# A change to a kernel

A Trainium2 kernel in raw Bass. Each change is traced through the code before it is run; then its result is given, and at the end why.

## The inputs

The reference program's inputs, by name, type and shape:

~~~text
L0_attn_x: float32 [8, 512, 128]
L0_attn_Q_w: float32 [16, 128, 64]
L0_attn_Q_b: float32 [16, 64]
L0_attn_K_w: float32 [16, 128, 64]
L0_attn_K_b: float32 [16, 64]
L0_attn_V_w: float32 [16, 128, 64]
L0_attn_V_b: float32 [16, 64]
L0_attn_O_w: float32 [16, 64, 128]
L0_attn_O_b: float32 [128]
L0_ffn_Wg: float32 [4, 128, 4]
L0_ffn_bg: float32 [4, 4]
L0_ffn_W1: float32 [4, 128, 512]
L0_ffn_b1: float32 [4, 512]
L0_ffn_W2: float32 [4, 512, 128]
L0_ffn_b2: float32 [4, 128]
L0_c: float32 [8, 128]
L0_wmod: float32 [128, 768]
~~~

## The kernel

This version passes the check below. Parts that the changes do not touch are left out, as marked.

~~~python
from contextlib import ExitStack
import concourse.bass as bass
from concourse import mybir
from concourse.alu_op_type import AluOpType as ALU
ACT = mybir.ActivationFunctionType
F32 = mybir.dt.float32
F32R = mybir.dt.float32r
AX_X = mybir.AxisListType.X
P = 128
EPS = 1e-5
NEG = -1.0e30
BIG = 3.0e38
def adaln_block(nc, ins, out):
    x_d, qw_d, qb_d, kw_d, kb_d, vw_d, vb_d, ow_d, ob_d, wg_d, bg_d, w1_d, b1_d, w2_d, b2_d, c_d, wmod_d = ins
    B, S, D = x_d.shape
    H, _, DH = qw_d.shape
    R, _, E = wg_d.shape
    F = w1_d.shape[2]
    TILES = S // P
    PAIRS = H // 2
    FC = F // P
    SCALE = float(DH) ** -0.5
    assert D == P and DH == 64 and S == 512 and TILES == 4 and H == 16 and E == 4
    P_OFF = [P * (i * (i + 1) // 2) for i in range(TILES + 1)]
    P_COLS = P_OFF[TILES]
# ... lines 26 to 29 left out
    BLOCKS = 2 * MOVED * P
# ... lines 31 to 33 left out
        [("q", 4, 0), ("k", 4, 0), ("v", 5, 0)],
        [("q", 5, 0), ("k", 5, 0), ("v", 6, 0)],
        [("q", 6, 0), ("k", 6, 0), ("v", 7, 0)],
        [("q", 7, 0), ("k", 7, 0)],
        [("q", 0, 1), ("k", 0, 1), ("v", 0, 1), ("v", 1, 1)],
        [("q", 1, 1), ("k", 1, 1), ("v", 2, 1)],
    ]
# ... lines 41 to 50 stand in the diff
    PLACE = {0: (0, 3 * P), 1: (5, 0), 2: (0, 0), 3: (2, 0)}
    def there(b):
        return not isinstance(b, int) or 0 <= b < B
    with ExitStack() as whole:
        def sb(ctx, name, shape, dt=F32):
            return ctx.enter_context(nc.sbuf_tensor(name, shape, dt))
        def sem(name):
            return whole.enter_context(nc.semaphore(name))
# ... lines 59 to 64 left out
        biasT = sb(whole, "biasT", [P, 48])
# ... lines 66 to 70 left out
        QB, KB, B1, B2, OB = 0, PAIRS, 2 * PAIRS, 2 * PAIRS + NB1, 2 * PAIRS + NB1 + E
        VB = OB + 1
        NROWS = VB + PAIRS
        earlier = sb(whole, "earlier", [P, E, E])
        ps = [whole.enter_context(nc.psum_tensor(f"bank{i}", [P, 512], F32)) for i in range(8)]
        dve_waited = sem("dve_waited")
# ... lines 77 to 85 left out
        w_hi = {"wo": sb(whole, "wo_hi", [P, H * DH], F32R)}
        w_lo = {"wo": sb(whole, "wo_lo", [P, H * DH], F32R)}
        norm2 = sb(whole, "norm2", [P, TILES * D])
        gated = sb(whole, "gated", [P, S])
        att = [sb(whole, f"att{i}", [P, S]) for i in range(2)]
# ... lines 91 to 97 left out
        with ExitStack() as ctx:
            for n in ("wq", "wk", "wv"):
                w_hi[n] = sb(ctx, n + "_hi", [P, H * DH], F32R)
                w_lo[n] = sb(ctx, n + "_lo", [P, H * DH], F32R)
            v_sb = [sb(ctx, f"v_sb{i}", [P, TILES, H // 2 * DH]) for i in range(2)]
            prob = sb(ctx, "prob", [P, 4, P_COLS])
# ... lines 104 to 106 left out
            blocks = sb(ctx, "blocks", [P, BLOCKS])
            q_sb = [sb(ctx, f"q_sb{i}", [P, S]) for i in range(2)]
            k_sb = [sb(ctx, f"k_sb{i}", [P, S]) for i in range(2)]
            h_f = gated
            h_hi = sb(ctx, "h_hi", [P, S], F32R)
            h_lo = sb(ctx, "h_lo", [P, S], F32R)
            norm1 = sb(ctx, "norm1", [P, TILES * D])
            mask = sb(ctx, "mask", [P, S])
# ... lines 115 to 120 stand in the diff
            rstd1 = sb(ctx, "rstd1", [P, TILES])
            raw = {n: prob[:, i, 0:H * DH] for i, n in enumerate(w_names)}
            wmod_raw = cur_all[:, 0:6 * D]
            c_sb = cur_all[0:B, 1024:1024 + D]
            c_act = cur_all[0:B, 1152:1152 + D]
            c_tanh = cur_all[0:B, 1280:1280 + D]
            siluT = cur_all[:, 1408:1408 + B]
            rows = cur_all[0:NROWS, 1536:1536 + P]
# ... lines 129 to 143 left out
        sp_waited = sem("sp_waited")
        blocks_in = sem("blocks_in")
        blocks_dram = nc.dram_tensor("prob_blocks", (2, P, BLOCKS), F32, kind="Internal").ap()
        pe_item = {n: sem("pe_" + n) for n in ("q", "k", "v", "h", "h2")}
        pe_s = sem("pe_s")
        pe_t = sem("pe_t")
        pe_pv = sem("pe_pv")
        pe_o = sem("pe_o")
        pe_yt = sem("pe_yt")
# ... lines 153 to 160 stand in the diff
        dve_y = sem("dve_y")
        dve_x1 = sem("dve_x1")
        dve_bn1 = sem("dve_bn1")
        dve_bn2 = sem("dve_bn2")
        dve_ve1 = sem("dve_ve1")
        dve_ve2 = sem("dve_ve2")
# ... lines 167 to 173 stand in the diff
        pool_rstd2 = sem("pool_rstd2")
        def after(eng, s, n):
            if not isinstance(n, int) or n > 0:
                eng.wait_ge(s, n)
        def nth(kind, index, b):
            per_row = {"q": PAIRS, "k": PAIRS, "v": 2 * TILES, "h": 1, "h2": 1}[kind]
            return b * per_row + index + 1
        def items(b, s, part):
            return [(kind, index, b + rel) for kind, index, rel in ITEMS[s] if there(b + rel) and (kind == "v") == (part == 1)]
        def bank_of(kind, index):
            return {"q": 0, "k": 1, "v": 3 if index == 1 else 2, "h": 3, "h2": 3}[kind]
        def scored(b, s):
            return (b, s + 1) if s + 1 < PAIRS else (b + 1, 0)
        def weighted(b, s):
            return (b, s - 1) if s else (b - 1, PAIRS - 1)
# ... lines 189 to 193 left out
        def tile_count(b, pair, i, h):
            return (b * PAIRS + pair) * 8 + TILE_ORDER.index(i) * 2 + h
# ... lines 196 to 251 left out
        cw_dram = nc.dram_tensor("expert_weights", (ROWS, E, S), F32, kind="Internal").ap()
# ... lines 253 to 270 left out
        def _(sp):
            sp.dma_start(c_sb, c_d).then_inc(ld_c, 16)
            xv = x_d.rearrange("b (t p) d -> p (b t) d", p=P)
            xs = x_sb[:, :].rearrange("p (n d) -> p n d", d=D)
            sp.dma_start(xs[:, 0:TILES, :], xv[:, 0:TILES, :]).then_inc(ld_x[0], 16)
            def load_weights(n, d):
                sp.dma_start(raw[n].rearrange("p (h d) -> p h d", d=DH), d.rearrange("h m d -> m h d")).then_inc(ld_w[n], 16)
            load_weights("wq", qw_d)
            load_weights("wk", kw_d)
            sp.dma_start(rows[QB:QB + PAIRS, :], qb_d.rearrange("(n two) d -> n (two d)", two=2)).then_inc(ld_bias, 16)
            sp.dma_start(rows[KB:KB + PAIRS, :], kb_d.rearrange("(n two) d -> n (two d)", two=2)).then_inc(ld_bias, 16)
            sp.dma_start(rows[B1:B1 + NB1, :], b1_d.rearrange("e (c f) -> (e c) f", f=P)).then_inc(ld_bias, 16)
            sp.dma_start(rows[B2:B2 + E, :], b2_d).then_inc(ld_bias, 16)
            sp.dma_start(rows[OB:OB + 1, :], ob_d.rearrange("(a m) -> a m", a=1)).then_inc(ld_bias, 16)
            sp.dma_start(rows[VB:VB + PAIRS, :], vb_d.rearrange("(n two) d -> n (two d)", two=2)).then_inc(ld_bias, 16)
            load_weights("wv", vw_d)
            sp.dma_start(raw["wo"].rearrange("p (n m) -> p n m", m=D),
                         ow_d.rearrange("(n two) d m -> (two d) n m", two=2)).then_inc(ld_w["wo"], 16)
            sp.dma_start(xs[:, TILES:, :], xv[:, TILES:, :]).then_inc(ld_x[1], 16)
            def load_experts(s):
                if s == 0:
                    sp.dma_start(w1_raw[:, :].rearrange("p (e f) -> p e f", e=E), w1_d.rearrange("e h f -> h e f")).then_inc(ld_ffn, 16)
                if s == 1:
                    sp.dma_start(w2_raw[:, :].rearrange("p (e c h) -> p e c h", e=E, c=FC),
                                 w2_d.rearrange("e (c p) h -> p e c h", p=P)).then_inc(ld_ffn, 16)
                if s == 2:
                    sp.dma_start(wg_sb[:, :].rearrange("p (r e) -> p r e", r=R), wg_d.rearrange("r h e -> h r e")).then_inc(ld_ffn, 16)
                if s == 3:
                    for t in range(TILES):
                        sp.dma_start(bg_sb[:, :, t, :], bg_d.partition_broadcast(P)).then_inc(ld_ffn, 16)
            def blocks_step(b, s):
                sp.wait_ge(dve_blocks, (b * PAIRS + s) * 2 + 2)
# ... lines 303 to 314 stand in the diff
            with sp.Fori(1, B) as b:
                for s in range(PAIRS):
                    blocks_step(b, s)
            out_v = out.rearrange("b (t p) d -> b p t d", p=P)
            def spread(k, q):
                sp.wait_ge(dve_gate, (q * ROWS + k) * GATE + GATE)
                for g in range(TILES):
                    sp.dma_start(cw_dram[k].rearrange("e (g t x) -> g t e x", g=TILES, x=32)[g],
                                 cwT[k][32 * g:32 * g + TILES * E, :]).then_inc(cw_out, 16)
                sp.wait_ge(cw_out, (q * ROWS + k) * (16 * TILES) + 16 * TILES)
                for e in range(E):
                    sp.dma_start(cwb[k][:, e, :], cw_dram[k, e].partition_broadcast(P)).then_inc(cw_in[k][e], 16)
            def store(k, pb):
                row = pb * ROWS + k
                sp.wait_ge(dve_res, row + 1)
                sp.dma_start(out_v[bass.ds(row, 1)].rearrange("b p t d -> p (b t) d"),
# ... lines 331 to 338 left out
            loops(sp, body)
            for half in range(2):
                sp.wait_ge(dve_res, B + half)
                sp.dma_start(out_v[B - 1, :, 2 * half:2 * half + 2, :],
                             x_sb[:, (B - 1) * S + half * HALF:(B - 1) * S + (half + 1) * HALF].rearrange("p (t d) -> p t d", d=D)
                             ).then_inc(stored, 16)
            sp.wait_ge(stored, 16 * (B + 1))
        @block.tensor
        def _(pe):
# ... lines 348 to 359 left out
            def bank_read(bank, b, s):
                row, pair = scored(b, s)
                if there(row):
                    after(pe, dve_min, tile_count(row, pair, 0 if bank < 2 else 3, bank % 2) + 1)
            def item(b, s, kind, index, row):
                bank_read(bank_of(kind, index), b, s)
                bank = ps[bank_of(kind, index)]
                if kind in ("q", "k", "v") and index == 0 and isinstance(row, int) and row == 0:
                    pe.wait_ge(pool_wlo if kind == "v" else dve_wlo, 2 if kind == "k" else 1)
                if kind in ("q", "k"):
                    if kind == "q" and index == 0:
                        pe.wait_ge(pool_hlo, row + 1)
                    w = slice(index * P, (index + 1) * P)
                    name = "w" + kind
                    three(bank[:, :], w_hi[name][:, w], w_lo[name][:, w], h_hi[:, :], h_lo[:, :]).then_inc(pe_item[kind], 1)
                if kind == "v":
                    half, t = divmod(index, TILES)
                    tok, cols = slice(t * P, (t + 1) * P), slice(half * 512, (half + 1) * 512)
                    three(bank[:, :], h_hi[:, tok], h_lo[:, tok], w_hi["wv"][:, cols], w_lo["wv"][:, cols]).then_inc(pe_item[kind], 1)
            def scores(b, s, i):
# ... lines 380 to 386 stand in the diff
                    late = [index + rel * 2 * TILES for kind, index, rel in ITEMS[s - 1] if kind == "v"]
                    if late:
                        after(pe, act_item["v"], nth("v", late[-1], b - 1 if s == 0 else b))
                    if s == 5:
                        after(pe, dve_item["h2"], b)
                    if s == 6 and there(b + 1):
                        after(pe, dve_item["h"], b + 2)
                tok, keys = slice(i * P, (i + 1) * P), slice(0, (i + 1) * P)
                bank, col = PLACE[i]
                for h in range(2):
                    half = slice(DH * h, DH * (h + 1))
                    nc.tensor.matmul(ps[bank + h][:, col:col + (i + 1) * P], q_sb[pair % 2][half, tok], k_sb[pair % 2][half, keys],
# ... lines 399 to 403 left out
                start = (2 * pair + h) % 4 * PT_COLS + PT_OFF[j] - PT_OFF[2]
                return pt[:, start:start + S - j * P]
            def values(b, s):
                row, pair = weighted(b, s)
                if pair % (PAIRS // 2) == 0:
                    after(pe, act_item["v"], nth("v", TILES * (pair * 2 // PAIRS) + TILES - 1, row))
# ... lines 410 to 416 stand in the diff
                for j in range(TILES):
                    for h in range(2):
                        head = pair * 2 + h
                        v = slice(head % (H // 2) * DH, (head % (H // 2) + 1) * DH)
                        last = nc.tensor.matmul(ps[4][h * DH:(h + 1) * DH, j * P:S], v_sb[head * 2 // H][:, j, v],
                                                weights_of(pair, h, j),
                                                start=(j == 0), stop=(j == TILES - 1))
# ... lines 424 to 431 stand in the diff
                    after(pe, dve_pt, b * PAIRS + s)
                for z, (h, i, j) in enumerate(TURNED[4 * g:4 * g + 4]):
                    col = P_OFF[i] + j * P
                    last = nc.tensor.transpose(ps[4 + g][:, z * P:(z + 1) * P], prob[:, (2 * s + h) % 4, col:col + P], ident[:, :])
                last.then_inc(pe_t, 1)
            def project(b, pair):
                after(pe, pool_alo, b * PAIRS + pair + 1)
# ... lines 439 to 442 left out
                w = slice(pair * D, (pair + 1) * D)
                three(ps[7][:, :], w_hi["wo"][:, w], w_lo["wo"][:, w], att_hi[pair % 2][:, :], att_lo[pair % 2][:, :],
                      start=(pair == 0), stop=(pair == PAIRS - 1)).then_inc(pe_o, 1)
            def turn_gated(row):
                after(pe, dve_y, row + 1)
                for t in range(TILES):
                    tok = slice(t * P, (t + 1) * P)
                    last = nc.tensor.transpose(ps[7][:, tok], gated[:, tok], ident[:, :])
                last.then_inc(pe_yt, 1)
            def turn_normal(kind, row, bank):
                after(pe, dve_norm1 if kind == "h" else dve_norm2, row + 1)
                src = norm1 if kind == "h" else norm2
                for t in range(TILES):
                    tok = slice(t * P, (t + 1) * P)
                    last = nc.tensor.transpose(bank[:, tok], src[:, tok], ident[:, :])
                last.then_inc(pe_item[kind], 1)
            def step(b, s):
                for part, i in ORDER["pe"]:
                    if part == "scores" and there(scored(b, s)[0]):
                        scores(b, s, i)
                    if part == "turn" and there(b):
                        if s == 2 and i == 0 and there(b - 1):
                            turn_gated(b - 1)
                        turn(b, s, i)
                    if part == "values" and there(weighted(b, s)[0]):
                        values(b, s)
                    if part == "items":
                        for what in items(b, s, i):
                            item(b, s, *what)
                    if part == "project" and there(projected(b, s)[0]):
                        project(*projected(b, s))
                    if (part, i, s) == ("rows", 0, 4) and there(b - 1):
                        bank_read(3, b, s)
                        turn_normal("h2", b - 1, ps[3])
                    if (part, i, s) == ("rows", 1, 5) and there(b + 1):
# ... lines 478 to 481 left out
            nc.tensor.transpose(ps[4][:, 0:NROWS], rows, ident[0:NROWS, 0:NROWS]).then_inc(su_pe, 1)
# ... lines 483 to 501 left out
            def hidden(n, q):
                k, e = divmod(n, E)
                if isinstance(q, int) and q == 0 and k == 0:
                    pe.wait_ge(dve_clo, 1)
                    if e in ACT_SPLITS:
                        pe.wait_ge(ffn_dve_wlo, ACT_SPLITS.index(e) + 1)
                    else:
                        pe.wait_ge(ffn_pool_wlo, 2 * POOL_SPLITS.index(e) + 1)
                for c in range(FC):
                    after(pe, dve_lo, q * (UNITS * FC) + (n - 1) * FC + c + 1)
                    w = slice(c * P, (c + 1) * P)
# ... lines 513 to 515 left out
            def expert(n, q):
                e = n % E
                after(pe, dve_share, q * UNITS + n - 1)
                if isinstance(q, int) and q == 0 and n < E:
                    if e in ACT_SPLITS:
                        pe.wait_ge(ffn_dve_wlo, len(ACT_SPLITS) + ACT_SPLITS.index(e) + 1)
                    else:
                        pe.wait_ge(ffn_pool_wlo, 2 * POOL_SPLITS.index(e) + 2)
# ... lines 524 to 530 left out
            def finish(k, pb):
                pe.wait_ge(dve_fin, pb * ROWS + k + 1)
                after(pe, dve_res, pb * ROWS + k)
                for t in range(TILES):
                    tok = slice(t * P, (t + 1) * P)
                    last = nc.tensor.transpose(ps[7][:, tok], fin[k][:, tok], ident[:, :])
                last.then_inc(pe_fin, 1)
            def body(pb, r, q, first, last):
                opening = first and not there(pb - 1)
# ... lines 540 to 546 stand in the diff
                    if last and n == LAST:
                        finish(0, pb)
                    if n == E - 1:
                        gate(1, r, q)
                    if n == LAST and not final:
                        gate(0, 0 if last else r + 1, q + 1)
                    hidden(n, q)
# ... lines 554 to 561 left out
                    if opening and n == 4:
                        turn_normal("h2", B - 1, ps[7])
# ... lines 564 to 568 left out
            for half in range(2):
                y, cols = ps[5 + half][:, 0:HALF], slice(half * HALF, (half + 1) * HALF)
# ... lines 571 to 576 left out
            for half in range(2):
                pe.wait_ge(dve_fin, B + half)
                for t in range(2):
                    tok = slice((2 * half + t) * P, (2 * half + t + 1) * P)
# ... lines 581 to 583 left out
        def _(act):
# ... lines 585 to 587 left out
            def split(name):
                act.wait_ge(ld_w[name], 16)
                nc.scalar.copy(w_hi[name][:, :], raw[name]).then_inc(su_whi, 1)
            split("wq")
            split("wk")
            def item(kind, index, row):
                bank = ps[bank_of(kind, index)]
                if kind == "q":
# ... lines 596 to 601 stand in the diff
                    nc.scalar.copy(v_sb[half][:, t, :], bank[:, :]).then_inc(act_item["v"], 1)
            def normed(row):
                act.wait_ge(dve_item["h"], row + 1)
                nc.scalar.copy(h_hi[:, :], h_f[:, :]).then_inc(act_item["h"], 1)
            def exps(b, pair, i):
                w = slice(P_OFF[i], P_OFF[i + 1])
                for h in range(2):
                    head = 2 * pair + h
                    after(act, dve_min, tile_count(b, pair, i, h) + 1)
                    if isinstance(b, int) and b == 0 and pair < 2 and i == TILE_ORDER[0]:
# ... lines 612 to 622 stand in the diff
            def step(b, s):
                for part, i in ORDER["act"]:
                    if part == "scores" and there(scored(b, s)[0]):
                        exps(*scored(b, s), i)
                    if part == "rows" and s == H_SLOT and there(b + 1):
# ... lines 628 to 635 stand in the diff
            normed(0)
            split("wv")
            split("wo")
            act.wait_ge(su_dve, 7)
            for s in (6, 7):
                step(-1, s)
            for s in range(PAIRS):
# ... lines 643 to 656 left out
            def gelu(n, q, c):
                act.wait_ge(pe_hid, q * (UNITS * FC) + n * FC + c + 1)
                b1 = B1 + (n % E) * FC + c
                nc.scalar.activation(ps[c][:, :], ps[c][:, :], ACT.Gelu_apprx_tanh,
                                     bias=biasT[:, b1:b1 + 1]).then_inc(act_hid, 1)
# ... lines 662 to 667 left out
            def load(k, pb):
                if there(pb - 1):
                    act.wait_ge(dve_fin, (pb - 1) * ROWS + k + 1)
                else:
                    act.wait_ge(dve_item["h2"], k + 1)
                act.sem_inc(act_waited, 1)
                nc.scalar.copy(cur[k][:, :], cur_all[:, bass.ds((pb * ROWS + k) * S, S)]).then_inc(act_cur, 1)
            def bring(k, pb):
                act.wait_ge(pool_clo, pb * (R * ROWS) if k else (pb - 1) * (R * ROWS) + 1)
                act.sem_inc(act_waited, 1)
                nc.scalar.copy(upcoming[:, :], cur_all[:, bass.ds((pb * ROWS + k) * S, S)]).then_inc(act_next, 1)
            def body(pb, r, q, first, last):
                for n in range(UNITS):
# ... lines 681 to 689 left out
                    high(n, q, 3)
                    if first and n == 0 and there(pb - 1):
                        bring(1, pb)
                    if last and n == 4 and not isinstance(pb, int):
                        bring(0, pb + 1)
                    if first and n == 2 and there(pb - 1):
                        load(1, pb)
                    if last and n == 6 and not isinstance(pb, int):
                        load(0, pb + 1)
            load(0, 0)
            nc.scalar.copy(cur_hi[0][:, :], cur_all[:, 0:S]).then_inc(act_chi, 1)
            act.wait_ge(ld_ffn, 16 * (3 + TILES))
            for e in ACT_SPLITS:
                nc.scalar.copy(w1_hi[:, e, :], w1_raw[:, e * F:(e + 1) * F]).then_inc(ffn_act_whi, 1)
            for e in ACT_SPLITS:
                w = slice(e * FC * D, (e + 1) * FC * D)
                nc.scalar.copy(w2_hi[:, e, :, :], w2_raw[:, w].rearrange("p (c d) -> p c d", d=D)).then_inc(ffn_act_whi, 1)
            load(1, 0)
            loops(act, body)
        @block.vector
# ... lines 710 to 719 stand in the diff
                nc.vector.tensor_scalar(h_f[:, :], ps[bank_of("h", 0)][:, :], modT[:, 1, bass.ds(row, 1)], modT[:, 0, bass.ds(row, 1)],
                                        ALU.mult, ALU.add).then_inc(dve_item["h"], 1)
            def minima(b, pair, i):
                w = (i + 1) * P
                bank, col = PLACE[i]
                for h in range(2):
                    after(dve, pe_s, tile_count(b, pair, 0 if i == 2 else i, h) + 1)
                    dve.sem_inc(dve_waited, 1)
                    nc.vector.tensor_tensor_reduce(neg_s[i][:, h, :], ps[bank + h][:, col:col + w], mask[:, S - w:S],
                                                   -SCALE, BIG, ALU.add, ALU.min, negmax[:, h, i:i + 1]).then_inc(dve_min, 1)
            def turned(b, s, g):
                after(dve, pe_t, (b * PAIRS + s) * 2 + g + 1)
                dve.sem_inc(dve_waited, 1)
# ... lines 733 to 739 stand in the diff
                turned_to = blocks[:, :].rearrange("p (j h t x) -> p h t j x", j=4, h=2, t=MOVED)
                for i in TILE_ORDER[2 * n:2 * n + 2]:
                    keys = min(2, i + 1)
                    last = nc.vector.transpose(turned_to[:, :, i:i + 3 * keys - 2:3, :, :],
                                               prob[:, 2 * s % 4:2 * s % 4 + 2, P_OFF[i]:P_OFF[i] + keys * P]
                                               .rearrange("p h (t j x) -> p h t j x", t=keys, j=4))
                last.then_inc(dve_blocks, 1)
            def inverse(b, pair, n):
# ... lines 748 to 753 stand in the diff
                for t in range(TILES):
                    last = nc.vector.bn_stats(stats[:, t, :], x_sb[:, bass.ds(row * S + t * D, D)])
                last.then_inc(s_bn, 1)
                after(dve, s_bn, row * 2 + 1)
                dve.sem_inc(dve_waited, 1)
                for t in range(TILES):
# ... lines 760 to 762 left out
                nc.vector.tensor_scalar(ve[:, :], mv[:, :, 1], EPS, None, ALU.add).then_inc(s_ve, 1)
            def normalise(row, norm, mv, rstd, s_rstd, s_norm):
                after(dve, s_rstd, row + 1)
                for t in range(TILES):
                    last = nc.vector.tensor_scalar(norm[:, t * D:(t + 1) * D], x_sb[:, bass.ds(row * S + t * D, D)],
                                                   mv[:, t, 0:1], rstd[:, t:t + 1], ALU.subtract, ALU.mult)
                last.then_inc(s_norm, 1)
            def gate_attention(row):
                after(dve, pe_o, (row + 1) * PAIRS)
                nc.vector.tensor_scalar(gated[:, :], ps[7][:, :], biasT[:, OB:OB + 1], modT[:, 2, bass.ds(row, 1)],
                                        ALU.add, ALU.mult).then_inc(dve_y, 1)
            def add_attention(row):
                after(dve, pe_yt, row + 1)
                xr = x_sb[:, bass.ds(row * S, S)]
                nc.vector.tensor_tensor(xr, ps[7][:, :], xr, ALU.add).then_inc(dve_x1, 1)
            def modulate2(row, bank):
                after(dve, pe_item["h2"], row + 1)
                nc.vector.tensor_scalar(cur_all[:, bass.ds(row * S, S)], bank[:, :], modT[:, 4, bass.ds(row, 1)],
                                        modT[:, 3, bass.ds(row, 1)], ALU.mult, ALU.add).then_inc(dve_item["h2"], 1)
            def rows_(b, s, i):
# ... lines 783 to 791 left out
                if (s, i) == (4, 1) and there(b - 1):
                    normalise(b - 1, norm2, mv2, rstd2, pool_rstd2, dve_norm2)
                if (s, i) == (4, 1) and there(b + 1):
                    normalise(b + 1, norm1, mv1, rstd1, pool_rstd1, dve_norm1)
# ... lines 796 to 799 left out
            def step(b, s):
                for part, i in ORDER["dve"]:
                    if part == "scores" and there(scored(b, s)[0]):
                        minima(*scored(b, s), i)
                    if part == "turn" and there(b):
                        turned(b, s, i)
                    if part == "blocks" and there(b):
# ... lines 807 to 816 stand in the diff
            nc.vector.tensor_scalar(siluT, ps[2][:, 128:128 + B], 0.5, None, ALU.mult).then_inc(su_dve, 1)
            dve.wait_ge(ld_x[0], 16)
            rows_(-1, 3, 0)
            rows_(-1, 4, 1)
            dve.wait_ge(su_pe, 2)
            nc.vector.tensor_copy(modT[:, :, :], ps[5][:, 0:6 * B].rearrange("p (j b) -> p j b", b=B)).then_inc(su_dve, 1)
# ... lines 823 to 826 left out
            nc.vector.tensor_scalar(ga_pos_v, g, 0.0, 2.0, ALU.is_ge, ALU.mult)
            nc.vector.tensor_scalar(ga_neg_v, g, -1.0, None, ALU.mult)
            nc.vector.tensor_scalar(modT[:, 1:5:3, :], modT[:, 1:5:3, :], 1.0, None, ALU.add).then_inc(su_dve, 1)
# ... lines 830 to 833 left out
            nc.vector.scalar_tensor_tensor(out=g, in0=ga_neg_v, scalar=0.25, in1=ga_pos_v, op0=ALU.max, op1=ALU.mult).then_inc(su_dve, 1)
# ... lines 835 to 840 left out
            nc.vector.tensor_copy(biasT[:, 0:NROWS], ps[4][:, 0:NROWS]).then_inc(su_dve, 1)
# ... lines 842 to 860 left out
            def gates(k, r, q, part):
# ... lines 862 to 864 left out
                if part == 0:
                    dve.wait_ge(pe_gate, q * ROWS + k + 1)
                    for g in range(TILES):
                        rows = slice(32 * g, 32 * g + 32)
                        last = nc.vector.transpose(turned_logit[rows, :, :].rearrange("p t x -> p (t x)"), ps[6][rows, P * g:P * g + P])
                    last.then_inc(dve_gate, 1)
                if part == 1:
                    dve.wait_ge(dve_gate, base + 1)
                    nc.vector.tensor_tensor(logit[:, :, :], turned_logit[:, :, 0:E], turned_logit[:, :, E:2 * E], ALU.add).then_inc(dve_gate, 1)
                if part == 2:
                    dve.wait_ge(dve_gate, base + 2)
                    nc.vector.tensor_tensor(logit[:, :, :], logit[:, :, :],
                                            bg_sb[:, bass.ds(r, 1), :, :].rearrange("p r t e -> p (r t) e"), ALU.add).then_inc(dve_gate, 1)
# ... lines 878 to 880 left out
                if part == 3:
                    dve.wait_ge(dve_gate, base + 5)
                    nc.vector.tensor_tensor(eq[:, :, :, :], eq[:, :, :, :],
                                            earlier[:, :, :].unsqueeze(1).to_broadcast([P, TILES, E, E]), ALU.mult).then_inc(dve_gate, 1)
                    dve.wait_ge(dve_gate, base + 6)
                    nc.vector.tensor_tensor(gt[:, :, :, :], gt[:, :, :, :], eq[:, :, :, :], ALU.add).then_inc(dve_gate, 1)
                if part == 4:
                    dve.wait_ge(dve_gate, base + 7)
                    nc.vector.tensor_reduce(rank[:, :, :], gt[:, :, :, :], AX_X, ALU.add).then_inc(dve_gate, 1)
                    dve.wait_ge(dve_gate, base + 8)
                    nc.vector.tensor_scalar(chosen[:, :, :], rank[:, :, :], 2.0, 0.5, ALU.is_lt, ALU.mult).then_inc(dve_gate, 1)
                if part == 5:
                    dve.wait_ge(dve_gate, base + 9)
                    nc.vector.tensor_tensor(picked[:, :, :], logit[:, :, :], chosen[:, :, :], ALU.mult).then_inc(dve_gate, 1)
                    dve.wait_ge(dve_gate, base + 10)
                    nc.vector.tensor_reduce(pair_sum[:, :], picked[:, :, :], AX_X, ALU.add).then_inc(dve_gate, 1)
                    dve.wait_ge(dve_gate, base + 11)
                    nc.vector.scalar_tensor_tensor(out=gap[:, :, :], in0=pair_sum[:, :].unsqueeze(2).to_broadcast([P, TILES, E]),
                                                   scalar=-1.0, in1=logit[:, :, :], op0=ALU.mult, op1=ALU.add).then_inc(dve_gate, 1)
            def weights(n, q):
                dve.wait_ge(act_tanh, q * ROWS + n // E + 1)
                done = q * ROWS + n // E
                nc.vector.scalar_tensor_tensor(out=cw2[:, 0:TILES * E].rearrange("p (t e) -> p t e", e=E), in0=th[:, :, :],
                                               scalar=1.0, in1=chosen[:, :, :], op0=ALU.add, op1=ALU.mult).then_inc(dve_gate, 1)
# ... lines 905 to 911 left out
            def shares(n, q):
# ... lines 913 to 916 left out
                nc.vector.scalar_tensor_tensor(out=share[n % 2][:, :], in0=ps[4 + n % 2][:, :], scalar=biasT[:, B2 + e:B2 + e + 1],
                                               in1=cwb[n // E][:, e, :], op0=ALU.add, op1=ALU.mult).then_inc(dve_share, 1)
            def finish(k, pb):
                dve.wait_ge(pool_cur, (pb * R + R - 1) * UNITS + (k + 1) * E)
                nc.vector.tensor_scalar(fin[k][:, :], cur[k][:, :], modT[:, 5, bass.ds(pb * ROWS + k, 1)], None,
                                        ALU.mult).then_inc(dve_fin, 1)
            def result(k, pb):
                dve.wait_ge(pe_fin, pb * ROWS + k + 1)
                xr = x_sb[:, bass.ds((pb * ROWS + k) * S, S)]
                nc.vector.tensor_tensor(xr, ps[7][:, :], xr, ALU.add).then_inc(dve_res, 1)
# ... lines 927 to 939 left out
            def body(pb, r, q, first, last):
                opening = first and not there(pb - 1)
                final = last and isinstance(pb, int)
                for n in range(UNITS):
# ... lines 944 to 985 left out
                    if opening and n == 3:
                        normalise(B - 1, norm2, mv2, rstd2, pool_rstd2, dve_norm2)
                    if opening and n == 5:
                        modulate2(B - 1, ps[7])
            dve.wait_ge(pe_pv, B * PAIRS)
# ... lines 991 to 996 left out
            def split_second_weights():
                for i, e in enumerate(ACT_SPLITS):
                    dve.wait_ge(ffn_act_whi, len(ACT_SPLITS) + i + 1)
                    w = slice(e * FC * D, (e + 1) * FC * D)
# ... lines 1001 to 1004 left out
            nc.vector.memset(cw2[:, :], 0.0).then_inc(dve_waited, 1)
# ... lines 1006 to 1011 left out
            nc.vector.tensor_scalar(fin[1][:, :], cur[1][:, :], scale, None, ALU.mult).then_inc(dve_last, 1)
            for half in range(2):
                cols = slice(half * HALF, (half + 1) * HALF)
                dve.wait_ge(pe_y, added + 1 + half)
                nc.vector.scalar_tensor_tensor(out=share[1][:, cols], in0=ps[5 + half][:, 0:HALF], scalar=biasT[:, B2 + E - 1:B2 + E],
                                               in1=cwb[1][:, E - 1, cols], op0=ALU.add, op1=ALU.mult).then_inc(dve_share, 1)
                dve.wait_ge(dve_last, 1)
                dve.wait_ge(dve_share, added + 1 + half)
                nc.vector.scalar_tensor_tensor(out=fin[1][:, cols], in0=share[1][:, cols], scalar=scale, in1=fin[1][:, cols],
                                               op0=ALU.mult, op1=ALU.add).then_inc(dve_fin, 1)
            for half in range(2):
                dve.wait_ge(pe_fin, B + half)
                xr = x_sb[:, (B - 1) * S + half * HALF:(B - 1) * S + (half + 1) * HALF]
                nc.vector.tensor_tensor(xr, ps[7 if half == 0 else 4][:, 0:HALF], xr, ALU.add).then_inc(dve_res, 1)
        @block.gpsimd
        def _(pool):
# ... lines 1028 to 1034 left out
            nc.gpsimd.affine_select(out=tri, in_=tri, compare_op=ALU.is_ge, fill=NEG, base=0,
                                    pattern=[[-1, P]], channel_multiplier=1).then_inc(su_const, 1)
            nc.gpsimd.memset(wg_all[:, :, :].bitcast(F32), 0.0).then_inc(pool_wg, 1)
            nc.gpsimd.memset(earlier[:, :, :], 1.0).then_inc(f_const, 1)
            pool.wait_ge(f_const, 1)
            nc.gpsimd.affine_select(out=earlier[:, :, :], in_=earlier[:, :, :], compare_op=ALU.is_gt, fill=0.0, base=0,
                                    pattern=[[1, E], [-1, E]], channel_multiplier=0).then_inc(f_const, 1)
# ... lines 1042 to 1059 stand in the diff
                nc.gpsimd.tensor_tensor(att_lo[pair % 2][:, :], att[pair % 2][:, :], att_hi[pair % 2][:, :].bitcast(F32),
                                        ALU.subtract).then_inc(pool_alo, 1)
            def root1(row):
                after(pool, dve_ve1, row + 1)
                nc.gpsimd.tensor_tensor(rstd1[:, :], ve1[:, :], minus_half[:, :], ALU.pow).then_inc(pool_rstd1, 1)
            def low(row):
                pool.wait_ge(act_item["h"], row + 1)
                nc.gpsimd.tensor_tensor(h_lo[:, :], h_f[:, :], h_hi[:, :].bitcast(F32), ALU.subtract).then_inc(pool_hlo, 1)
            def step(b, s):
                for part, i in ORDER["pool"]:
                    if part == "split":
# ... lines 1071 to 1078 stand in the diff
                        root1(b + 1)
                    if (part, i, s) == ("rows", 1, H_SLOT) and there(b + 1):
                        low(b + 1)
            root1(0)
            low(0)
            for n, name in enumerate(("wv", "wo")):
                pool.wait_ge(su_whi, n + 3)
# ... lines 1086 to 1096 left out
            def split_cur(k, q, src):
                pool.sem_inc(pool_waited, 1)
                nc.gpsimd.tensor_scalar(cur_hi[k][:, :], src, 1.0, 1.0, ALU.mult, ALU.mult).then_inc(pool_chi, 1)
                pool.wait_ge(pool_chi, q * ROWS + k)
                nc.gpsimd.tensor_tensor(cur_lo[k][:, :], src, cur_hi[k][:, :].bitcast(F32), ALU.subtract).then_inc(pool_clo, 1)
            def add(n, q):
# ... lines 1103 to 1105 left out
                nc.gpsimd.tensor_tensor(cur[k][:, :], cur[k][:, :], share[n % 2][:, :], ALU.add).then_inc(pool_cur, 1)
# ... lines 1107 to 1113 left out
            def body(pb, r, q, first, last):
                for n in range(UNITS):
                    if n >= 2:
                        if first and n % E == 2:
                            pool.wait_ge(act_cur, pb * ROWS + n // E + 1)
                        add(n - 2, q)
                    elif not (first and not there(pb - 1)):
                        add(n + UNITS - 2, q - 1)
# ... lines 1122 to 1125 left out
                    if n == 5 and not (last and isinstance(pb, int)):
                        pool.wait_ge(pe_gate, q * ROWS + 2)
                        pool.sem_inc(pool_waited, 1)
# ... lines 1129 to 1135 left out
            def split_weights(raw, hi, lo, count):
                nc.gpsimd.tensor_scalar(hi, raw, 1.0, 1.0, ALU.mult, ALU.mult).then_inc(ffn_pool_whi, 1)
# ... lines 1138 to 1143 left out
            pool.wait_ge(dve_item["h2"], 2)
            split_cur(1, 0, cur_all[:, S:2 * S])
            pool.wait_ge(ld_ffn, 16 * (3 + TILES))
            for i, e in enumerate(POOL_SPLITS):
                w = slice(e * F, (e + 1) * F)
# ... lines 1149 to 1152 left out
            add(UNITS - 2, PAIRED * R - 1)
_INS = ["L0_attn_x", "L0_attn_Q_w", "L0_attn_Q_b", "L0_attn_K_w", "L0_attn_K_b", "L0_attn_V_w", "L0_attn_V_b", "L0_attn_O_w",
        "L0_attn_O_b", "L0_ffn_Wg", "L0_ffn_bg", "L0_ffn_W1", "L0_ffn_b1", "L0_ffn_W2", "L0_ffn_b2", "L0_c", "L0_wmod"]
def kernel(**inputs):
# ... lines 1157 to 1161 left out
    for name in _INS:
        a = np.ascontiguousarray(inputs[name])
        arrays["in_" + name] = a
        args.append(nc.dram_tensor("in_" + name, a.shape, mybir.dt.from_np(a.dtype), kind="ExternalInput").ap())
    out = nc.dram_tensor("out_x", inputs["L0_attn_x"].shape, F32, kind="ExternalOutput").ap()
# ... lines 1167 to 1169 left out
~~~

## The check

Each version is built for the chip and then run in the instruction-level simulator with its race detector on. The run must end, and the outputs must be finite and agree with the reference within bounds. A version can fail by a data race, a semaphore race, a deadlock, NaN or inf, wrong values, a read of memory that it has not written, or a refusal by the build. The simulator fills memory that was never written with NaN and refuses most reads of bytes that still belong to an earlier tile.

## Change 1, to the kernel above

~~~diff
--- before.py
+++ after.py
@@ -41,10 +41,10 @@
     ORDER = {
         "pe": [("scores", 1), ("scores", 2), ("scores", 0), ("scores", 3), ("turn", 0), ("turn", 1),
                ("items", 0), ("project", 0), ("rows", 1), ("items", 1), ("values", 0), ("rows", 0)],
-        "act": [("scores", 1), ("scores", 2), ("scores", 0), ("turn", 0), ("items", 0), ("scores", 3), ("items", 1), ("values", 0), ("rows", 0)],
-        "dve": [("rows", 0), ("scores", 1), ("scores", 2), ("scores", 0), ("blocks", 0), ("scores", 3), ("rows", 4), ("blocks", 1), ("rows", 1),
-                ("inverse", 0), ("items", 0), ("turn", 1), ("inverse", 1), ("rows", 2), ("rows", 3)],
-        "pool": [("rows", 0), ("split", 0), ("inverse", 0), ("inverse", 1), ("rows", 1)],
+        "act": [("scores", 1), ("scores", 2), ("scores", 0), ("turn", 0), ("items", 0), ("scores", 3), ("items", 1), ("rows", 0)],
+        "dve": [("blocks", 0), ("blocks", 1), ("rows", 0), ("scores", 1), ("scores", 2), ("scores", 0), ("scores", 3), ("rows", 4), ("rows", 1),
+                ("inverse", 0), ("turn", 1), ("values", 0), ("inverse", 1), ("rows", 2), ("rows", 3)],
+        "pool": [("rows", 0), ("split", 0), ("rows", 1)],
     }
     TILE_ORDER = (1, 2, 0, 3)
     H_SLOT = 5
@@ -115,6 +115,7 @@
             negmax = sb(ctx, "negmax", [P, 2, TILES])
             sums = sb(ctx, "sums", [P, 4, TILES])
             rinv = sb(ctx, "rinv", [P, 4, TILES])
+            rinvb = sb(ctx, "rinvb", [P, 2, S])
             bn1 = sb(ctx, "bn1", [P, TILES, 6])
             mv1 = sb(ctx, "mv1", [P, TILES, 2])
             ve1 = sb(ctx, "ve1", [P, TILES])
@@ -153,8 +154,7 @@
         act_item = {n: sem("act_" + n) for n in ("q", "k", "v", "h")}
         act_exp = sem("act_exp")
         act_pt = sem("act_pt")
-        act_att = sem("act_att")
-        dve_item = {n: sem("dve_" + n) for n in ("q", "k", "v", "h", "h2")}
+        dve_item = {n: sem("dve_" + n) for n in ("h", "h2")}
         dve_min = sem("dve_min")
         dve_pt = sem("dve_pt")
         dve_rinv = sem("dve_rinv")
@@ -167,7 +167,11 @@
         dve_norm1 = sem("dve_norm1")
         dve_norm2 = sem("dve_norm2")
         pool_hlo = sem("pool_hlo")
-        pool_prob = sem("pool_prob")
+        dve_att = sem("dve_att")
+        rinv_out = sem("rinv_out")
+        rinv_in = sem("rinv_in")
+        rinv_dram = nc.dram_tensor("inverse_sums", (2, 2, TILES, P), F32, kind="Internal").ap()
+        pool_att = sem("pool_att")
         pool_ahi = sem("pool_ahi")
         pool_alo = sem("pool_alo")
         pool_rstd1 = sem("pool_rstd1")
@@ -303,12 +307,24 @@
                 sp.sem_inc(sp_waited, 1)
                 after(sp, blocks_in, (b * PAIRS + s - 1) * 64)
                 sp.dma_start(blocks_dram[s % 2], blocks[:, :]).then_inc(blocks_out, 16)
+                sp.wait_ge(dve_rinv, (b * PAIRS + s) * 2 + 2)
+                sp.sem_inc(sp_waited, 1)
+                after(sp, rinv_in, (b * PAIRS + s - 1) * 32)
+                heads = slice(2 * s % 4, 2 * s % 4 + 2)
+                sp.dma_start(rinv_dram[s % 2].rearrange("h t p -> p (h t)"),
+                             rinv[:, heads, :].rearrange("p h t -> p (h t)")).then_inc(rinv_out, 16)
                 sp.wait_ge(blocks_out, (b * PAIRS + s) * 16 + 16)
                 sp.sem_inc(sp_waited, 1)
                 after(sp, pe_pv, b * PAIRS + s - 1)
                 for j in range(4):
                     sp.dma_start(pt0[32 * j:32 * j + 32, s % 2, :, :],
                                  blocks_dram[s % 2].rearrange("(i a) (j x) -> j a i x", i=4, j=4)[j]).then_inc(blocks_in, 16)
+                sp.wait_ge(rinv_out, (b * PAIRS + s) * 16 + 16)
+                sp.sem_inc(sp_waited, 1)
+                after(sp, dve_att, b * PAIRS + s - 1)
+                for h in range(2):
+                    sp.dma_start(rinvb[DH * h:DH * (h + 1), s % 2, :],
+                                 rinv_dram[s % 2, h].rearrange("t p -> (t p)").partition_broadcast(DH)).then_inc(rinv_in, 16)
             for s in range(PAIRS):
                 blocks_step(0, s)
                 load_experts(s)
@@ -380,7 +396,7 @@
                 row, pair = scored(b, s)
                 if i == 1:
                     after(pe, act_item["q"], nth("q", pair, row))
-                    after(pe, dve_item["k"], nth("k", pair, row))
+                    after(pe, act_item["k"], nth("k", pair, row))
                     if there(b):
                         after(pe, dve_pt, b * PAIRS + s)
                 if i == 3:
@@ -410,7 +426,7 @@
                 if there(b):
                     after(pe, act_pt, b * PAIRS + s + 1)
                 else:
-                    after(pe, act_att, row * PAIRS + pair)
+                    after(pe, dve_att, row * PAIRS + pair)
                     after(pe, act_pt, row * PAIRS + pair + 1)
                 after(pe, dve_pt, row * PAIRS + pair + 1)
                 after(pe, blocks_in, (row * PAIRS + pair) * 64 + 64)
@@ -424,8 +440,8 @@
                 last.then_inc(pe_pv, 1)
             def turn(b, s, g):
                 if g == 0:
-                    after(pe, pool_prob, (b * PAIRS + s) * 2 + 2)
-                    after(pe, act_att, b * PAIRS + s - 1)
+                    after(pe, act_exp, (b * PAIRS + s) * 8 + 8)
+                    after(pe, dve_att, b * PAIRS + s - 1)
                 elif there(scored(b, s)[0]):
                     after(pe, dve_min, tile_count(*scored(b, s), 1, g - 1) + 1)
                 else:
@@ -540,7 +556,7 @@
                 final = last and isinstance(pb, int)
                 for n in range(UNITS):
                     if opening and n == 0:
-                        pe.wait_ge(act_att, B * PAIRS)
+                        pe.wait_ge(dve_att, B * PAIRS)
                         gate(0, r, q)
                     if first and n == 3 and there(pb - 1):
                         finish(1, pb - 1)
@@ -596,6 +612,10 @@
                     act.wait_ge(pe_item["q"], nth("q", index, row))
                     nc.scalar.activation(q_sb[index % 2][:, :], bank[:, :], ACT.Identity,
                                          bias=biasT[:, QB + index:QB + index + 1]).then_inc(act_item["q"], 1)
+                if kind == "k":
+                    act.wait_ge(pe_item["k"], nth("k", index, row))
+                    nc.scalar.activation(k_sb[index % 2][:, :], bank[:, :], ACT.Identity,
+                                         bias=biasT[:, KB + index:KB + index + 1]).then_inc(act_item["k"], 1)
                 if kind == "v":
                     half, t = divmod(index, TILES)
                     act.wait_ge(pe_item["v"], nth("v", index, row))
@@ -612,11 +632,6 @@
                         act.wait_ge(dve_wlo if pair == 0 else pool_wlo, h + 1)
                     nc.scalar.activation(prob[:, head % 4, w], neg_s[i][:, h, :], ACT.Exp, scale=-1.0,
                                          bias=negmax[:, h, i:i + 1], accum_out=sums[:, head % 4, i:i + 1]).then_inc(act_exp, 1)
-            def attended(b, pair):
-                after(act, pe_pv, b * PAIRS + pair + 1)
-                after(act, pool_alo, b * PAIRS + pair - 1)
-                nc.scalar.activation(att[pair % 2][:, :], ps[4][:, :], ACT.Identity,
-                                     bias=biasT[:, VB + pair:VB + pair + 1]).then_inc(act_att, 1)
             def turned(b, s):
                 after(act, pe_t, (b * PAIRS + s) * 2 + 1)
                 nc.scalar.copy(pt_place(s, 0), ps[4][:, :]).then_inc(act_pt, 1)
@@ -628,8 +643,6 @@
                         normed(b + 1)
                     if part == "turn" and there(b):
                         turned(b, s)
-                    if part == "values" and there(weighted(b, s)[0]):
-                        attended(*weighted(b, s))
                     if part == "items":
                         for what in items(b, s, i):
                             item(*what)
@@ -710,10 +723,14 @@
         def _(dve):
             dve.wait_ge(su_tanh, 1)
             nc.vector.scalar_tensor_tensor(out=c_act, in0=c_tanh, scalar=1.0, in1=c_sb, op0=ALU.add, op1=ALU.mult).then_inc(su_dve, 1)
-            def key(index, row):
-                dve.wait_ge(pe_item["k"], nth("k", index, row))
-                nc.vector.tensor_scalar(k_sb[index % 2][:, :], ps[bank_of("k", index)][:, :], biasT[:, KB + index:KB + index + 1], None,
-                                        ALU.add).then_inc(dve_item["k"], 1)
+            def attended(b, pair):
+                after(dve, pe_pv, b * PAIRS + pair + 1)
+                dve.sem_inc(dve_waited, 1)
+                after(dve, rinv_in, (b * PAIRS + pair) * 32 + 32)
+                dve.sem_inc(dve_waited, 1)
+                after(dve, pool_alo, b * PAIRS + pair - 1)
+                dve.sem_inc(dve_waited, 1)
+                nc.vector.tensor_tensor(att[pair % 2][:, :], ps[4][:, :], rinvb[:, pair % 2, :], ALU.mult).then_inc(dve_att, 1)
             def modulate1(row):
                 dve.wait_ge(pe_item["h"], row + 1)
                 after(dve, pool_hlo, row)
@@ -733,7 +750,7 @@
                 bank = ps[4 + g][:, 0:256]
                 nc.vector.tensor_copy(pt_place(s, g), bank).then_inc(dve_pt, 1)
             def turn_blocks(b, s, n):
-                after(dve, pool_prob, (b * PAIRS + s) * 2 + n + 1)
+                after(dve, act_exp, (b * PAIRS + s) * 8 + n * 4 + 4)
                 if n == 0:
                     after(dve, blocks_out, (b * PAIRS + s) * 16)
                 dve.sem_inc(dve_waited, 1)
@@ -748,6 +765,7 @@
                 heads = slice(2 * pair % 4, 2 * pair % 4 + 2)
                 tiles = slice(0, 4, 3) if n else slice(1, 3)
                 after(dve, act_exp, (b * PAIRS + pair) * 8 + n * 4 + 4)
+                after(dve, rinv_out, (b * PAIRS + pair - 1) * 16)
                 nc.vector.reciprocal(rinv[:, heads, tiles], sums[:, heads, tiles]).then_inc(dve_rinv, 1)
             def moments(row, stats, mv, ve, s_bn, s_ve):
                 dve.sem_inc(dve_waited, 1)
@@ -807,10 +825,8 @@
                         turn_blocks(b, s, i)
                     if part == "inverse" and there(scored(b, s)[0]):
                         inverse(*scored(b, s), i)
-                    if part == "items":
-                        for kind, index, row in items(b, s, 0):
-                            if kind == "k":
-                                key(index, row)
+                    if part == "values" and there(weighted(b, s)[0]):
+                        attended(*weighted(b, s))
                     if part == "rows":
                         rows_(b, s, i)
             dve.wait_ge(su_pe, 1)
@@ -1042,18 +1058,12 @@
             def root2(row):
                 after(pool, dve_ve2, row + 1)
                 nc.gpsimd.tensor_tensor(rstd2[:, :], ve2[:, :], minus_half[:, :], ALU.pow).then_inc(pool_rstd2, 1)
-            def normalise(b, pair, n):
-                after(pool, dve_rinv, (b * PAIRS + pair) * 2 + n + 1)
+            def split(b, pair):
+                after(pool, dve_att, b * PAIRS + pair + 1)
                 pool.sem_inc(pool_waited, 1)
-                for h in range(2):
-                    head = (2 * pair + h) % 4
-                    for i in TILE_ORDER[2 * n:2 * n + 2]:
-                        w = slice(P_OFF[i], P_OFF[i + 1])
-                        last = nc.gpsimd.tensor_scalar(prob[:, head, w], prob[:, head, w], rinv[:, head, i:i + 1], 1.0,
-                                                       ALU.mult, ALU.mult)
-                last.then_inc(pool_prob, 1)
-            def split(b, pair):
-                after(pool, act_att, b * PAIRS + pair + 1)
+                nc.gpsimd.tensor_scalar(att[pair % 2][:, :], att[pair % 2][:, :], biasT[:, VB + pair:VB + pair + 1], 1.0,
+                                        ALU.add, ALU.mult).then_inc(pool_att, 1)
+                pool.wait_ge(pool_att, b * PAIRS + pair + 1)
                 pool.sem_inc(pool_waited, 1)
                 nc.gpsimd.tensor_scalar(att_hi[pair % 2][:, :], att[pair % 2][:, :], 1.0, 1.0, ALU.mult, ALU.mult).then_inc(pool_ahi, 1)
                 after(pool, pool_ahi, b * PAIRS + pair + 1)
@@ -1071,8 +1081,6 @@
                         row, pair = projected(b, s)
                         if there(row):
                             split(row, pair)
-                    if part == "inverse" and there(scored(b, s)[0]):
-                        normalise(*scored(b, s), i)
                     if (part, i, s) == ("rows", 0, 3) and there(b - 1):
                         root2(b - 1)
                     if (part, i, s) == ("rows", 0, 3) and there(b + 1):
~~~

### Trace

1. Inventory of the diff.
- ORDER: act loses `("values", 0)`. dve runs `blocks` 0 and 1 first, loses `items` and gains `values`. pool loses `inverse`.
- New SBUF buffer `rinvb` [P, 2, S], 4096 bytes per partition.
- Semaphores `act_att`, `pool_prob` and `dve_item["q"/"k"/"v"]` go. `dve_att`, `rinv_out`, `rinv_in` and `pool_att` come, with DRAM `rinv_dram` (2, 2, 4, 128).
- SP `blocks_step`: one store of `rinv`, two broadcast loads into `rinvb`.
- PE: `scores` waits `act_item["k"]`; `values`, `turn` and the opening `gate` wait `dve_att`; `turn` 0 waits `act_exp`.
- ACT: evacuates k from bank 1 and no longer runs `attended`.
- DVE: `attended` multiplies `ps[4]` by `rinvb`; `turn_blocks` waits `act_exp`; `inverse` waits `rinv_out`.
- Pool: `normalise` is gone; `split` adds the V bias in place.

2. Arithmetic. The old code scaled `prob` by 1/sum and then formed PV plus bias. The new one forms PV of raw exponentials, multiplies by 1/sum per query column, then adds `biasT[:, VB + pair]`. `ps[4]` holds (h, d) on partitions and tokens on columns. `rinvb[64h:64h+64]` receives head h's four tiles as (t p), which is token order. `"h t p -> p (h t)"` stores `rinv[p, h, t]` at the matching place, since h steps 512 and t steps 128. The values agree, and raw exponentials are at most about 1.

3. Operands. `attended` takes one PSUM and one SBUF input, which VectorE may do. Pool touches only SBUF. The DRAM side of the `rinv` store has a last dim of step 128; the Trainium skill's DMA page makes that one descriptor per element, 1024 in all, slow but far below 65,535 per engine. The SBUF total cannot be formed from the printed lines.

4. `rinv` reuse, n = b*8 + pair. `inverse(n)` overwrites the heads of n-2 after `rinv_out` reaches (n-1)*16, so stores 0..n-2 have landed. For n = 2 it waits for 16, which is store 0. SP waits `rinv_out` at n*16+16 inside step n, so one store is in flight at a time. SP also waits `dve_rinv` at 2n+2, both halves. Tiles {1,2} then {0,3} match the `act_exp` counts 8n+4 and 8n+8.

5. `rinvb` and `rinv_dram` reuse. The load for n waits `dve_att >= n-1`, so attended 0..n-2 is over and slot n%2 is free. The store for n waits `rinv_in >= (n-1)*32`. Could loads of n-1 fill that count early? The DMA page warns that two DMAs in flight sharing a semaphore can do this. The older `blocks_in` has the same form, (n-1)*64 against `pe_pv >= n-1`, and that version is accepted. Nothing in the new form distinguishes it from what the detector accepted.

6. `prob`, `sums` and `neg_s`. `exps(p)` overwrites `prob` slots of p-2. It waits for `dve_min` of p, produced in DVE step p-1, after `turn_blocks(p-2)` in step p-2. Minima wait `pe_s` of p, issued after PE `turn(p-2)`; matmuls complete in program order. `sums` of p-2 is read in DVE step p-3. `neg_s` is rewritten by minima(p) after `inverse(p-1, 1)` waited for all exps of p-1. These close.

7. k moved to ACT. Items q and k share part 0, and `biasT` is written before ACT's `act.wait_ge(su_dve, 7)`, already needed for q. `k_sb[index % 2]` of pair 4 is written after `pe_item["k"]`; the PE issued scores of pair 2 before that item. `scores` waits `nth("k", pair, row)` before touching banks 0 and 1. Closed.

8. Deadlock in a middle step n. DVE: blocks(n), minima(n+1), inverse(n+1, 0), turned(n, 1), attended(n-1), inverse(n+1, 1). Attended needs `pe_pv = n`. PE `values(n-1)` needs `dve_pt >= n`, `act_pt >= n+1` and `blocks_in` n*64. Those come from earlier DVE work, from ACT's turned(n) and from SP step n-1. `rinv_in` n*32 comes from SP step n-1, which waits `dve_att >= n-2`, reached one DVE step earlier. Pool's `alo >= n-2` needs splits up to n-3. No cycle. First trips: counts of zero or less are skipped by `after`.

9. `ps[4]`, `att` and `att_hi`. `turn(n, 0)` waits `dve_att >= n-1`, covering `values(n-2)`. `att[p%2]` waits for `pool_alo >= p-1`. Pool's bias add is followed by `pool.wait_ge(pool_att, ...)`. `att_hi` reuse after project(p-2) followed from `pe_pv` through `act_att`, and follows from `pe_pv` through `dve_att` now. Closed.

10. Last trip. The attended of pair 8B-1 belongs to step (B, 0). PE's `else` branch in `values` shows that the PE runs it. DVE's closing steps are in left-out lines, so whether DVE runs that step cannot be read.

11. Waits lost with the ACT block. Removed `attended` held `after(act, pe_pv, b * PAIRS + pair + 1)`. On the last pair that was 8B: ACT passed it only once the PE had finished every read of `v_sb`, `pt` and `pt0`. What holds ACT now? Its last attention work is `turned(B-1, 7)`, which waits `pe_t` at (8B-1)*2+1. PE `values` of pairs 8B-2 and 8B-1 are issued after that transpose.

12. What ACT does next. `load(0, 0)` waits `act.wait_ge(dve_item["h2"], 1)`, row 0's h2, long since done, then writes `cur[0]`. `cur_hi[0]` follows. `w1_hi` and `w2_hi` wait `ld_ffn`, whose loads SP issues during row 0. `load(1, 0)` waits for h2 = 2. None implies `pe_pv = 8B`. The attention buffers live in `ExitStack() as ctx`, and the expert-phase tiles come afterwards, so they can take the same bytes as `v_sb`, `pt` or `pt0`. DVE has its own guard, `dve.wait_ge(pe_pv, B * PAIRS)`; Pool inherits one through `split`. ACT's printed one is the deleted line.

13. Could a left-out ACT line hold a guard? Lines 643 to 656 and 662 to 667 are not printed, nor are the expert-phase placements. Even a guard on `pe_pv` would miss a new reader: DVE reads `rinvb` in the last attended, after `pe_pv` reaches 8B. Only a wait on `dve_att` or something later would cover it where an ACT-written tile overlaps `rinvb`.

14. Weighing. The steady-state protocol closes in values, slots and progress. The fault best supported by printed lines is the missing order between the last PE reads of attention buffers and ACT's first expert-phase writes into reused SBUF. It depends on unseen placement. The unseen DVE closing step is a lesser chance of a hang, and space a smaller one. The forecast is a data race at the phase change, with moderate confidence.

Verdict before the run: it fails with a data race (chance of passing: 42 in 100).

### Result

The version was refused by the build.

~~~text
ValueError: Your last dimension for inverse_sums ap.ap=[[1, 128], [128, 8]] isn't contiguous! This results in O(n) DMAs for 1 element each. Fix or silence with `dma_start(..., allow_slow_non_contiguous=True)` or `with nc.allow_non_contiguous_dma(reason=...)`, which add [1, 1] padding
  line 1175, in kernel: adaln_block(nc, args, out)
  line 274, in adaln_block: @block.sync
  line 329, in _: blocks_step(0, s)
  line 314, in blocks_step: sp.dma_start(rinv_dram[s % 2].rearrange("h t p -> p (h t)"),
~~~

## Trying a fix

The message says that an access pattern of `inverse_sums` ends in a dimension of step 128 and count 8, one element per descriptor. It comes from the new store in `blocks_step`: `"h t p -> p (h t)"` makes p the outer step of 1 and (h t) the inner step of 128. Step 3 of the trace saw that step but took it only as slow; the build refuses it. Storing as (p, h t) would only move the fault to the broadcast load, whose tokens would then step by 8. The token dimension must become the free one on chip before the store. A VectorE 32x32 transpose supplies that: `rinv` padded to 32 columns puts head and tile on partitions, 32 tokens contiguous, stored by four DMAs as `spread` does.

~~~diff
--- before.py
+++ after.py
@@ -115,5 +115,6 @@
             negmax = sb(ctx, "negmax", [P, 2, TILES])
             sums = sb(ctx, "sums", [P, 4, TILES])
-            rinv = sb(ctx, "rinv", [P, 4, TILES])
+            rinv = sb(ctx, "rinv", [P, 8, TILES])
+            rinv_t = sb(ctx, "rinv_t", [P, 2, 32])
             rinvb = sb(ctx, "rinvb", [P, 2, S])
             bn1 = sb(ctx, "bn1", [P, TILES, 6])
@@ -169,4 +170,5 @@
         pool_hlo = sem("pool_hlo")
         dve_att = sem("dve_att")
+        dve_rinvt = sem("dve_rinvt")
         rinv_out = sem("rinv_out")
         rinv_in = sem("rinv_in")
@@ -308,10 +310,11 @@
                 after(sp, blocks_in, (b * PAIRS + s - 1) * 64)
                 sp.dma_start(blocks_dram[s % 2], blocks[:, :]).then_inc(blocks_out, 16)
-                sp.wait_ge(dve_rinv, (b * PAIRS + s) * 2 + 2)
+                sp.wait_ge(dve_rinvt, b * PAIRS + s + 1)
                 sp.sem_inc(sp_waited, 1)
                 after(sp, rinv_in, (b * PAIRS + s - 1) * 32)
-                heads = slice(2 * s % 4, 2 * s % 4 + 2)
-                sp.dma_start(rinv_dram[s % 2].rearrange("h t p -> p (h t)"),
-                             rinv[:, heads, :].rearrange("p h t -> p (h t)")).then_inc(rinv_out, 16)
+                for g in range(4):
+                    start = 32 * g + 2 * TILES * (s % 2)
+                    sp.dma_start(rinv_dram[s % 2].rearrange("h t (a x) -> a (h t) x", a=4, x=32)[g],
+                                 rinv_t[start:start + 2 * TILES, s % 2, :]).then_inc(rinv_out, 16)
                 sp.wait_ge(blocks_out, (b * PAIRS + s) * 16 + 16)
                 sp.sem_inc(sp_waited, 1)
@@ -320,5 +323,5 @@
                     sp.dma_start(pt0[32 * j:32 * j + 32, s % 2, :, :],
                                  blocks_dram[s % 2].rearrange("(i a) (j x) -> j a i x", i=4, j=4)[j]).then_inc(blocks_in, 16)
-                sp.wait_ge(rinv_out, (b * PAIRS + s) * 16 + 16)
+                sp.wait_ge(rinv_out, (b * PAIRS + s) * 64 + 64)
                 sp.sem_inc(sp_waited, 1)
                 after(sp, dve_att, b * PAIRS + s - 1)
@@ -722,4 +725,7 @@
         @block.vector
         def _(dve):
+            nc.vector.memset(rinv[:, :, :], 0.0).then_inc(dve_rinv, 1)
+            dve.wait_ge(dve_rinv, 1)
+            dve.sem_inc(dve_waited, 1)
             dve.wait_ge(su_tanh, 1)
             nc.vector.scalar_tensor_tensor(out=c_act, in0=c_tanh, scalar=1.0, in1=c_sb, op0=ALU.add, op1=ALU.mult).then_inc(su_dve, 1)
@@ -766,6 +772,13 @@
                 tiles = slice(0, 4, 3) if n else slice(1, 3)
                 after(dve, act_exp, (b * PAIRS + pair) * 8 + n * 4 + 4)
-                after(dve, rinv_out, (b * PAIRS + pair - 1) * 16)
+                if n == 0:
+                    dve.sem_inc(dve_waited, 1)
+                    after(dve, dve_rinvt, b * PAIRS + pair)
                 nc.vector.reciprocal(rinv[:, heads, tiles], sums[:, heads, tiles]).then_inc(dve_rinv, 1)
+                if n == 1:
+                    after(dve, dve_rinv, (b * PAIRS + pair) * 2 + 3)
+                    dve.sem_inc(dve_waited, 1)
+                    after(dve, rinv_out, (b * PAIRS + pair - 1) * 64)
+                    nc.vector.transpose(rinv_t[:, pair % 2, :], rinv[:, :, :].rearrange("p h t -> p (h t)")).then_inc(dve_rinvt, 1)
             def moments(row, stats, mv, ve, s_bn, s_ve):
                 dve.sem_inc(dve_waited, 1)
~~~

Both sides of each store now end in 32 contiguous tokens, and the broadcast load keeps its contiguous 512. The memset gives the padding defined bytes and one extra count, so the transpose waits for 2n+3. The two slots of `rinv_t` are reused after stores up to n-2, 64 counts each. Space grows by 320 bytes and one semaphore. The first fault hid everything later: the phase-change race of steps 11 to 13 and the shared count of `rinv_in` remain the main risks. Chance of passing: 50 in 100.

The patched version failed with a data race.

~~~text
RaceCondition: Single-core race (core 0)
READ(v_sb1) without proper synchronization with prior op WRITE(cur0) which is Activation instruction #787, but this READ is only synchronized with Activation instructions through #786.
Prior Instruction I-5238 : ACT TensorCopy out=[dt.float32@cur0_set:[[512, 128], [1, 512]]] in=[dt.float32@cur_all_set:[[4096, 128], [1, 512]]]  update:S[act_cur]++1
Current Instruction I-2205 :  PE Matmult wait:S[blocks_in]>=4032 out=[dt.float32@bank4_set:[[512, 64], [1, 512]]] in=[dt.float32@pt0_set:[[3584, 128], [32, 4], [448, 4], [1, 32]], dt.float32@v_sb1_set+256:[[2048, 128], [1, 64]]] start_tensor_calc=True stop_tensor_calc=False tile_size=(128, 64) tile_position=(0, 0) 
~~~

### A second try, on top of the first

The first fault is gone: the build accepts the stores, and the run now shows the fault it hid, the one of trace steps 11 and 12. The read is the PE's in `values`: `blocks_in` at 4032 is 63*64, so row*8+pair is 62, and pair 6 of the last row reads `v_sb1`. The write is `load(0, 0)`, whose copy into `cur0` increments `act_cur`. `cur0` reuses bytes of `v_sb1`, and `load` waits only for `dve_item["h2"]`, long met. The old `attended` on ACT waited for `pe_pv` up to B*PAIRS; change 1 moved it to VectorE and dropped that order. ACT needs a wait before its first expert write. `dve_att` at B*PAIRS follows the last `pe_pv` and also the last read of `rinvb`, so it covers more than `pe_pv`.

~~~diff
--- before.py
+++ after.py
@@ -713,4 +713,6 @@
                     if last and n == 6 and not isinstance(pb, int):
                         load(0, pb + 1)
+            act.wait_ge(dve_att, B * PAIRS)
+            act.sem_inc(act_waited, 1)
             load(0, 0)
             nc.scalar.copy(cur_hi[0][:, :], cur_all[:, 0:S]).then_inc(act_chi, 1)
~~~

VectorE raises `dve_att` to B*PAIRS only after the last PE read of `v_sb`, `pt0` and `pt`, so every ACT write after the new wait is ordered behind them. The PE already waits for the same count before its opening gate, and nothing that leads to the last `attended` needs an ACT instruction placed after `load(0, 0)`, so no cycle arises. Left are an expert tile on `rinvb` written by another engine, and wrong values, neither yet shown by a run. Chance of passing: 77 in 100.

The patched version passed the check.

The check passes, confirming the new wait and the accepted stores; the patched version was not run on a chip. The patch cures both faults and keeps the normalisation after PV. It costs an on-chip transpose and four stores in place of one. `dve_att` waits longer than the reported race needs; `pe_pv` at the same place would order the reported read. The added `dve_rinvt` wait before `reciprocal` is not proven necessary. The first try says that the token dimension must become the free one on chip; that is one way, and the message also offers an explicit allowance for the slow pattern. The loads of two successive pairs still share `rinv_in`.

## Why change 1 failed

The deciding rule comes from the message: in raw Bass, as here, `dma_start` refuses an access pattern whose last dimension is not contiguous unless the call or its context allows it. The Trainium skill's DMA page gives the cost of such a pattern, one descriptor per element. Before the change the inverse sums never left SBUF: Pool's `normalise` read `rinv` in place.

The second fault has its own rule. Bytes that change owner at the phase change need an order from the last reader to the first new writer, and a wait for row 0's h2 gives none. Before the change ACT's own `attended` supplied that order.

On a chip. The build refuses this version, so no program exists and nothing reaches a chip.

The trace in hindsight. Step 3 went wrong. It found the right property, "a last dim of step 128", and the right count, but tested it only against the per-engine descriptor limit and called it slow. It took a slow pattern for an accepted one, without asking whether the builder checks contiguity. The other new DMAs end in a contiguous run; this store alone puts the transposed axes on the DRAM side.

Steps 11 and 12 hold: once the build accepted the stores, the run reported the race that they predicted. A build refusal precedes any race, so step 14, which forecast the race as the result, was wrong for this version. Step 13's further concern, an ACT-written tile over `rinvb`, is covered in the patched version, which waits on `dve_att`.

To carry over. For every DMA that a change adds, write out both access patterns as [step, count] pairs. A last dimension with a step above 1 and a count above 1, as here from `"h t p -> p (h t)"` on DRAM, is refused in a raw Bass kernel such as this one unless the call or its context carries the explicit allowance. When work moves to another engine, list the waits that the old engine loses with it.
